# A change to a kernel

A Trainium2 kernel in raw Bass. Each change is traced through the code before it is run; then its result is given, and at the end why.

## The reference

~~~python
import numpy as np
import jax
import jax.numpy as jnp
def _softmax(x, axis=-1):
    return jax.nn.softmax(x, axis=axis)
def _gelu(x):
    return jax.nn.gelu(x, approximate=True)
def _silu(x):
    return jax.nn.silu(x)
def _sigmoid(x):
    return jax.nn.sigmoid(x)
def _layernorm(x, axis=-1, eps=1e-05):
    m = jnp.mean(x, axis=axis, keepdims=True)
    v = jnp.var(x, axis=axis, keepdims=True)
    return (x - m) / jnp.sqrt(v + eps)
def _scatter_add(tgt, idx, src, axis=0):
    return tgt.at[idx].add(src)
def _segment_sum(src, seg, n):
    return jax.ops.segment_sum(src, seg, n)
kernel_name = 'mk_adj_preln_d1_adj_r2_e3f1a6'
def setup_inputs(seed: int=0):
    np.random.seed(seed)
    _w = jnp.asarray
    def _rec_inputs():
        import jax
        import jax.numpy as jnp
        _gk = jax.random.key(seed)
        x = 0.5001 + 0.2887 * jax.random.normal(jax.random.fold_in(_gk, 1), (8192, 64), jnp.float32)
        _a = jax.random.bernoulli(jax.random.fold_in(_gk, 2), 0.000244141, (8192, 8192))
        _a = jnp.logical_or(_a, jnp.eye(8192, dtype=bool))
        _af = _a.astype(jnp.float32)
        _af = _af * jax.random.uniform(jax.random.fold_in(_gk, 3), (8192, 8192), jnp.float32, 0.05, 1)
        adj = _af
        return (x, adj)
    x, adj = _rec_inputs()
    def _L0_gnn_setup():
        import jax, jax.numpy as jnp
        import numpy as np
        N = 5000
        DIM = 64
        F_CONST = 1.0
        B_CONST = 0.1
        R_CONST = 0.01
        key = jax.random.key(seed)
        k1, k2 = jax.random.split(key)
        t = jnp.zeros((1,), dtype=jnp.float32)
        x = jax.random.uniform(k1, (N, DIM), dtype=jnp.float32)
        A = jax.random.uniform(k2, (N, N), dtype=jnp.float32)
        return {'t': t, 'x': x, 'A': A}
    _L0_gnn_all = _L0_gnn_setup()
    _L0_gnn_in = {k: v for k, v in _L0_gnn_all.items() if k in ('t',)}
    del _L0_gnn_all
    return {'x': x, 'adj': adj, 'L0_gnn_t': _L0_gnn_in['t']}
def reference(x, adj, L0_gnn_t):
    import jax
    import jax.numpy as jnp
    def _L0_gnn_ref(t, x, A):
        import jax, jax.numpy as jnp
        import numpy as np
        N = 5000
        DIM = 64
        F_CONST = 1.0
        B_CONST = 0.1
        R_CONST = 0.01
        Ax = A @ x
        outer = R_CONST * jnp.sum(x * Ax, axis=1, keepdims=True)
        return F_CONST - B_CONST * x - outer
    h = jnp.maximum(_layernorm(x, axis=-1), 0.0)
    x = x + _L0_gnn_ref(L0_gnn_t, h, adj)
    return x
_drawn_inputs = setup_inputs
def setup_inputs(seed=0):
    import zlib
    import numpy as np
    out = dict(_drawn_inputs(seed))
    spreads = {}
    factors = {}
    for name, (base, spread) in spreads.items():
        noise = np.random.default_rng([zlib.crc32(name.encode()), seed]).standard_normal(out[name].shape)
        drawn = base * np.exp(spread * noise) if base else spread * noise
        out[name] = jnp.asarray(drawn.astype(out[name].dtype))
    for name, factor in factors.items():
        out[name] = (out[name] * factor).astype(out[name].dtype)
    return out
~~~

## The kernel

This version passes the check below.

~~~python
import concourse.bass as bass
from concourse import mybir
from contextlib import ExitStack
def gnn_layer(nc: bass.Bass, x: bass.AP, adj: bass.AP, out: bass.AP):
    fp32 = mybir.dt.float32
    fp32r = mybir.dt.float32r
    i32 = mybir.dt.int32
    ALU = mybir.AluOpType
    ACT = mybir.ActivationFunctionType
    AX = mybir.AxisListType
    F_CONST, B_CONST, R_CONST, EPS = 1.0, 0.1, 0.01, 1e-5
    HI_MASK = -4096
    P = 128
    N, D = x.shape
    R = 8
    NB = N // (P * R)
    NT = NB * R
    SLOTS = 4
    NI = NT // SLOTS
    RB = R // SLOTS
    HC = N // 2
    BANK = 512
    BANKS = 8
    BUFS = [(0, 3), (3, 3), (6, 2)]
    NP = len(BUFS) * N // (BANKS * BANK)
    RP = SLOTS * NP
    def piece_banks(u):
        return BUFS[u % len(BUFS)]
    def piece_columns(u):
        first, n = piece_banks(u)
        return u // len(BUFS) * BANKS * BANK + first * BANK, n * BANK
    NQ = 4
    QB = NB // NQ
    QT = QB * R
    NU = NT // 4
    UQ = NU // NQ
    PARTS = 2
    PT = QT // PARTS
    PU = UQ // PARTS
    TB = 2
    PIECES = [piece_columns(u)[1] for u in range(NP)]
    HALVES = [sum(PIECES[:3]), sum(PIECES[3:])]
    TAIL = [HALVES] * (2 * SLOTS - 1) + [[sum(PIECES[:2]), sum(PIECES[2:4]), PIECES[4], PIECES[5]]]
    TAIL_LOADS = [[(sum(widths[:i]), w) for i, w in enumerate(widths)] for widths in TAIL]
    NW = NT - len(TAIL)
    x_v = x.rearrange("(b p r) d -> p b (r d)", p=P, r=R)
    out_v = out.rearrange("(b p r) d -> p b (r d)", p=P, r=R)
    adj_v = adj.rearrange("(b p r) c -> b r p c", p=P, r=R)
    ctx = ExitStack()
    with ctx:
        def sb(name, shape, dt):
            return ctx.enter_context(nc.sbuf_tensor(name, shape, dt))
        def sem(name):
            return ctx.enter_context(nc.semaphore(name))
        adj_rows = sb("adj_rows", [P, SLOTS, N], fp32)
        hT = sb("hT", [P, N], fp32r)
        weights = sb("weights", [P, 2, 2, P], fp32r)
        base = sb("base", [P, NB, R * D], fp32)
        h = sb("h", [P, NQ, QT, D], fp32)
        hilo = sb("hilo", [P, 2, PT, 2, D], fp32)
        total = sb("total", [P, NQ, QT], fp32)
        squares = sb("squares", [P, NQ, QT], fp32)
        std = sb("std", [P, NQ, QT], fp32)
        rstd = sb("rstd", [P, NQ, QT], fp32)
        newton = sb("newton", [P, NQ, QT], fp32)
        eps = sb("eps", [P, 2], fp32)
        ident = sb("ident", [P, P], fp32)
        partial = sb("partial", [P, NT, NP], fp32)
        unread = sb("unread", [P, NP], fp32)
        outer = sb("outer", [P, R], fp32)
        gram = ctx.enter_context(nc.psum_tensor("gram", [P, BANKS * BANK], fp32))
        def sq(q):
            return gram[:, q % 2 * QT * D:(q % 2 + 1) * QT * D].rearrange("p (t d) -> p t d", d=D)
        def bank(n):
            b = BANKS - TB + n % TB
            return gram[:, b * BANK:(b + 1) * BANK]
        x_loaded = [sem(f"x_loaded{q}") for q in range(NQ)]
        adj_loaded = [sem(f"adj_loaded{s}") for s in range(SLOTS)]
        piece_loaded = [[sem(f"piece_loaded{k}_{j}") for j in range(max(len(TAIL[k]), len(TAIL[k + SLOTS])))]
                        for k in range(SLOTS)]
        ident_zeroed = sem("ident_zeroed")
        ident_ready = sem("ident_ready")
        eps_ready = sem("eps_ready")
        dve_step = sem("dve_step")
        centred = sem("centred")
        squared = sem("squared")
        squares_summed = sem("squares_summed")
        std_ready = sem("std_ready")
        split = sem("split")
        decay_ready = sem("decay_ready")
        base_ready = sem("base_ready")
        transposed = sem("transposed")
        hT_ready = sem("hT_ready")
        weights_ready = sem("weights_ready")
        gram_ready = sem("gram_ready")
        gram_used = sem("gram_used")
        outer_ready = sem("outer_ready")
        out_ready = sem("out_ready")
        last_begun = sem("last_begun")
        last_ready = sem("last_ready")
        stored = sem("stored")
        block = ctx.enter_context(nc.Block())
        @block.sync
        def _(sp):
            def load(b, r, first=0, end=N):
                sp.dma_start(adj_rows[:, r % SLOTS, first:end],
                             adj_v[b, r, :, first:end]).then_inc(adj_loaded[r % SLOTS], 16)
            def slot_used(b, r, pieces):
                sp.wait_ge(gram_used, (b * RB + (r // SLOTS - 1)) * RP + (r % SLOTS * NP + pieces))
            for q in range(NQ):
                sp.dma_start(base[:, q * QB:(q + 1) * QB, :], x_v[:, q * QB:(q + 1) * QB, :]).then_inc(x_loaded[q], 16)
            for r in range(SLOTS):
                load(0, r)
            for r in range(SLOTS, R):
                slot_used(0, r, NP // 2)
                load(0, r, 0, HC)
                slot_used(0, r, NP)
                load(0, r, HC, N)
            with sp.Fori(1, NB - 1) as b:
                for r in range(R):
                    slot_used(b, r, NP)
                    load(b, r)
            for r in range(R):
                slot_used(NB - 1, r, NP)
                t = NT - R + r
                if t < NW:
                    load(NB - 1, r)
                else:
                    for j, (c, w) in enumerate(TAIL_LOADS[t - NW]):
                        sp.dma_start(adj_rows[:, r % SLOTS, c:c + w],
                                     adj_v[NB - 1, r, :, c:c + w]).then_inc(piece_loaded[r % SLOTS][j], 16)
            for b in range(NB - 1):
                sp.wait_ge(out_ready, (b + 1) * R)
                sp.dma_start(out_v[:, b, :], base[:, b, :]).then_inc(stored, 16)
            for first, end in ((0, R - 4), (R - 4, R - 2)):
                sp.wait_ge(out_ready, NT - R + end)
                sp.dma_start(out_v[:, NB - 1, first * D:end * D],
                             base[:, NB - 1, first * D:end * D]).then_inc(stored, 16)
        @block.gpsimd
        def _(pool):
            nc.gpsimd.memset(ident[:, :], 0.0).then_inc(ident_zeroed, 1)
            pool.wait_ge(ident_zeroed, 1)
            nc.gpsimd.affine_select(out=ident[:, :], in_=ident[:, :], compare_op=ALU.not_equal, fill=1.0, base=0,
                                    pattern=[[-1, P]], channel_multiplier=1).then_inc(ident_ready, 1)
            pool.wait_ge(split, PARTS * NQ)
            for q in range(NQ):
                nc.gpsimd.tensor_scalar(h[:, q, :, :], h[:, q, :, :], -B_CONST, F_CONST,
                                        ALU.mult, ALU.add).then_inc(decay_ready, 1)
                pool.wait_ge(decay_ready, q + 1)
                b_q = base[:, q * QB:(q + 1) * QB, :].rearrange("p b (r d) -> p (b r) d", r=R)
                nc.gpsimd.tensor_tensor(b_q, b_q, h[:, q, :, :], ALU.add).then_inc(base_ready, 1)
        @block.vector
        def _(dve):
            steps = [0]
            def chain(ins):
                steps[0] += 1
                ins.then_inc(dve_step, 1)
                dve.wait_ge(dve_step, steps[0])
            def over_features(a):
                return a.unsqueeze(2).to_broadcast([P, QT, D])
            def centre(q):
                x_q = base[:, q * QB:(q + 1) * QB, :].rearrange("p b (r d) -> p (b r) d", r=R)
                dve.wait_ge(x_loaded[q], 16)
                chain(nc.vector.reduce_sum(total[:, q, :], x_q, AX.X))
                nc.vector.scalar_tensor_tensor(out=h[:, q, :, :], in0=over_features(total[:, q, :]), scalar=1.0 / D,
                                               in1=x_q, op0=ALU.mult, op1=ALU.subtract).then_inc(centred, 1)
            def sum_squares(q):
                dve.wait_ge(squared, q + 1)
                nc.vector.reduce_sum(squares[:, q, :], sq(q), AX.X).then_inc(squares_summed, 1)
            def normalise(q):
                dve.wait_ge(std_ready, q + 1)
                dve.wait_ge(squares_summed, q + 1)
                y, t = rstd[:, q, :], newton[:, q, :]
                chain(nc.vector.reciprocal(y, std[:, q, :]))
                chain(nc.vector.scalar_tensor_tensor(out=t, in0=squares[:, q, :], scalar=D * EPS, in1=y,
                                                     op0=ALU.add, op1=ALU.mult))
                chain(nc.vector.scalar_tensor_tensor(out=t, in0=t, scalar=0.5 / D, in1=y, op0=ALU.mult, op1=ALU.mult))
                chain(nc.vector.scalar_tensor_tensor(out=t, in0=t, scalar=1.5, in1=y, op0=ALU.subtract, op1=ALU.mult))
                chain(nc.vector.scalar_tensor_tensor(out=h[:, q, :, :], in0=h[:, q, :, :], scalar=0.0,
                                                     in1=over_features(t), op0=ALU.min, op1=ALU.mult))
                for k in range(PARTS):
                    part = q * PARTS + k
                    if part >= 2:
                        dve.wait_ge(transposed, PU * (part - 1))
                    h_k = h[:, q, k * PT:(k + 1) * PT, :]
                    hi = hilo[:, part % 2, :, 0, :]
                    lo = hilo[:, part % 2, :, 1, :]
                    chain(nc.vector.tensor_single_scalar(hi.bitcast(i32), h_k.bitcast(i32), HI_MASK, ALU.bitwise_and))
                    nc.vector.tensor_tensor(lo, h_k, hi, ALU.subtract).then_inc(split, 1)
            nc.vector.memset(eps[:, :], EPS).then_inc(eps_ready, 1)
            centre(0)
            centre(1)
            sum_squares(0)
            for q in range(NQ):
                if q + 2 < NQ:
                    centre(q + 2)
                if q + 1 < NQ:
                    sum_squares(q + 1)
                normalise(q)
            def sum_columns(k, c, w, accum):
                a = adj_rows[:, k, c:c + w]
                products = gram[:, c % (BANKS * BANK):c % (BANKS * BANK) + w]
                return nc.vector.scalar_tensor_tensor(out=a, in0=a, scalar=-R_CONST, in1=products,
                                                      op0=ALU.mult, op1=ALU.mult, accum_out=accum)
            def sum_row_tile(i, k):
                for u in range(NP):
                    dve.wait_ge(gram_ready, i * RP + (k * NP + u + 1))
                    c, w = piece_columns(u)
                    sum_columns(k, c, w, partial[:, i * SLOTS + k, u:u + 1]).then_inc(gram_used, 1)
            for k in range(SLOTS):
                dve.wait_ge(adj_loaded[k], 16)
                sum_row_tile(0, k)
            with dve.Fori(1, NI - 2) as i:
                for k in range(SLOTS):
                    dve.wait_ge(adj_loaded[k], i * 16 + 32)
                    sum_row_tile(i, k)
            def piece_landed(k, c):
                for j, (first, _) in enumerate(TAIL_LOADS[k]):
                    if first == c:
                        uses = 1 if k < SLOTS or j >= len(TAIL[k - SLOTS]) else 2
                        dve.wait_ge(piece_loaded[k % SLOTS][j], 16 * uses)
            for k in range(len(TAIL)):
                for u in range(NP):
                    c, w = piece_columns(u)
                    piece_landed(k, c)
                    dve.wait_ge(gram_ready, (NW + k) * NP + u + 1)
                    sum_columns(k % SLOTS, c, w, partial[:, NW + k, u:u + 1]).then_inc(gram_used, 1)
            dve.wait_ge(gram_used, NT * NP)
            dve.wait_ge(out_ready, NT)
            y = base[:, NB - 1, (R - 1) * D:R * D]
            last_sum = partial[:, NT - 1, NP - 1:NP].to_broadcast([P, D])
            nc.vector.tensor_tensor(y, last_sum, y, ALU.add).then_inc(last_ready, 1)
        @block.tensor
        def _(pe):
            def gram_piece(k, u):
                c, w = piece_columns(u)
                for s in range(2):
                    for j in range(0, w, BANK):
                        out_j = gram[:, (c + j) % (BANKS * BANK):(c + j) % (BANKS * BANK) + BANK]
                        ins = nc.tensor.matmul(out_j, weights[:, k % 2, s, :], hT[:, c + j:c + j + BANK],
                                               start=(s == 0), stop=(s == 1))
                ins.then_inc(gram_ready, 1)
            def transpose(n):
                part = n // PU
                if n % PU == 0:
                    pe.wait_ge(split, part + 1)
                if n >= TB:
                    pe.wait_ge(hT_ready, n - TB + 1)
                for r in range(4):
                    rows = hilo[:, part % 2, n % PU * 4 + r, :, :].rearrange("p s d -> p (s d)")
                    ins = nc.tensor.transpose(bank(n)[:, r * P:(r + 1) * P], rows, ident[:, :])
                ins.then_inc(transposed, 1)
            pe.wait_ge(ident_ready, 1)
            for n in range(2 * UQ):
                transpose(n)
            pe.wait_ge(squares_summed, NQ)
            pe.wait_ge(weights_ready, 1)
            pe.wait_ge(hT_ready, UQ)
            gram_piece(0, 0)
            for n in range(2 * UQ, 3 * UQ):
                transpose(n)
            pe.wait_ge(hT_ready, 2 * UQ)
            gram_piece(0, 1)
            for n in range(3 * UQ, NU):
                transpose(n)
            pe.wait_ge(hT_ready, NU)
            gram_piece(0, 2)
            def buffer_free(i, m):
                pe.wait_ge(gram_used, i * RP + (m - 2))
            def second_half(i, k):
                for u in range(NP // 2, NP):
                    buffer_free(i, k * NP + u)
                    gram_piece(k, u)
            def first_half(i, k):
                pe.wait_ge(weights_ready, i * SLOTS + (k + 1))
                for u in range(NP // 2):
                    buffer_free(i, k * NP + u)
                    gram_piece(k, u)
            with pe.Fori(0, NI - 1) as i:
                for k in range(SLOTS):
                    second_half(i, k)
                    first_half(i, k + 1)
            for k in range(SLOTS):
                second_half(NI - 1, k)
                if k + 1 < SLOTS:
                    first_half(NI - 1, k + 1)
        @block.scalar
        def _(act):
            def square(q):
                act.wait_ge(centred, q + 1)
                if q >= 2:
                    act.wait_ge(squares_summed, q - 1)
                nc.scalar.activation(sq(q), h[:, q, :, :], ACT.Square).then_inc(squared, 1)
            def root(q):
                act.wait_ge(squares_summed, q + 1)
                nc.scalar.activation(std[:, q, :], squares[:, q, :], ACT.Sqrt, scale=1.0 / D,
                                     bias=eps[:, 0:1]).then_inc(std_ready, 1)
            def take_hT(n):
                act.wait_ge(transposed, n + 1)
                b, first = n * 4 // R, n * 4 % R
                src = bank(n).rearrange("k (r p) -> k p r", r=4)
                dst = hT[:, b * P * R:(b + 1) * P * R].rearrange("k (p r) -> k p r", r=R)[:, :, first:first + 4]
                nc.scalar.copy(dst, src).then_inc(hT_ready, 1)
            def lay_weights(b, r):
                rows = hT[:, :].rearrange("k (b p r) -> k b r p", r=R, p=P)
                nc.scalar.copy(weights[:, r % 2, 0, :], rows[:, b, r, :])
                nc.scalar.copy(weights[0:D, r % 2, 1, :], rows[D:2 * D, b, r, :])
                nc.scalar.copy(weights[D:2 * D, r % 2, 1, :], rows[0:D, b, r, :]).then_inc(weights_ready, 1)
            act.wait_ge(eps_ready, 1)
            nc.scalar.activation(eps[:, 1:2], eps[:, 1:2], ACT.Sqrt)
            square(0)
            square(1)
            root(0)
            square(2)
            root(1)
            for n in range(2):
                take_hT(n)
            square(3)
            for n in range(2, UQ):
                take_hT(n)
            root(2)
            act.wait_ge(hT_ready, UQ)
            lay_weights(0, 0)
            for n in range(UQ, 2 * UQ):
                take_hT(n)
            root(3)
            for n in range(2 * UQ, NU):
                take_hT(n)
            act.wait_ge(hT_ready, NU)
            lay_weights(0, 1)
            def finish(b, r):
                act.wait_ge(gram_used, b * (R * NP) + (r + 1) * NP)
                nc.scalar.activation(unread[:, 0:NP], partial[:, b * R + r, :], ACT.Copy,
                                     accum_out=outer[:, r:r + 1]).then_inc(outer_ready, 1)
                act.wait_ge(outer_ready, b * R + (r + 1))
                y = base[:, b, r * D:(r + 1) * D]
                nc.scalar.activation(y, y, ACT.Identity, bias=outer[:, r:r + 1]).then_inc(out_ready, 1)
            def store(b, first, end):
                act.dma_start(out_v[:, b, first * D:end * D], base[:, b, first * D:end * D]).then_inc(stored, 16)
            def next_weights(b, r):
                act.wait_ge(gram_ready, b * (R * NP) + (r - 1) * NP)
                lay_weights(b, r)
            for r in range(1, R):
                if r == 1:
                    act.wait_ge(base_ready, 1)
                else:
                    next_weights(0, r)
                if r >= 2:
                    finish(0, r - 2)
            act.wait_ge(base_ready, NQ)
            with act.Fori(1, NB) as b:
                for r in range(R):
                    next_weights(b, r)
                    if r < 2:
                        finish(b - 1, r + R - 2)
                    else:
                        finish(b, r - 2)
            finish(NB - 1, R - 2)
            act.wait_ge(out_ready, NT - 1)
            store(NB - 1, R - 2, R - 1)
            y = base[:, NB - 1, (R - 1) * D:R * D]
            act.wait_ge(gram_used, NT * NP - 2)
            nc.scalar.activation(unread[:, 0:NP - 2], partial[:, NT - 1, 0:NP - 2], ACT.Copy,
                                 accum_out=outer[:, R - 1:R]).then_inc(outer_ready, 1)
            act.wait_ge(outer_ready, NT)
            nc.scalar.activation(y, y, ACT.Identity, bias=outer[:, R - 1:R]).then_inc(last_begun, 1)
            act.wait_ge(last_begun, 1)
            act.wait_ge(gram_used, NT * NP - 1)
            nc.scalar.activation(y, y, ACT.Identity, bias=partial[:, NT - 1, NP - 2:NP - 1]).then_inc(out_ready, 1)
            act.wait_ge(last_ready, 1)
            store(NB - 1, R - 1, R)
            act.wait_ge(stored, 16 * (NB + 3))
def kernel(x, adj, L0_gnn_t):
    import numpy as np
    import concourse.bacc as bacc
    from concourse.bass_utils import run_bass_kernel_spmd
    nc = bacc.Bacc("TRN2", target_bir_lowering=False, num_devices=1)
    arrays = {"x": np.ascontiguousarray(x), "adj": np.ascontiguousarray(adj)}
    ins = [nc.dram_tensor(name, a.shape, mybir.dt.from_np(a.dtype), kind="ExternalInput").ap()
           for name, a in arrays.items()]
    out = nc.dram_tensor("out", arrays["x"].shape, mybir.dt.float32, kind="ExternalOutput").ap()
    gnn_layer(nc, *ins, out)
    result = run_bass_kernel_spmd(nc, [arrays], core_ids=[0])
    return result.results[0]["out"]
~~~

## The check

Each version is built for the chip and then run in the instruction-level simulator with its race detector on. The run must end, and the outputs must be finite and agree with the reference within bounds. A version can fail by a data race, a semaphore race, a deadlock, NaN or inf, wrong values, a read of memory that it has not written, or a refusal by the build. The simulator fills memory that was never written with NaN and refuses most reads of bytes that still belong to an earlier tile.

## Change 1, to the kernel above

~~~diff
--- before.py
+++ after.py
@@ -12,7 +12,7 @@
     HI_MASK = -4096
     P = 128
     N, D = x.shape
-    R = 8
+    R = 16
     NB = N // (P * R)
     NT = NB * R
     SLOTS = 4
~~~

### Trace

1. Hunk by hunk. The only hunk changes `R = 8` to `R = 16`. With N = 8192, P = 128, D = 64 this alters NB (8 to 4), RB (2 to 4), QB (2 to 1), the shapes of `base` and `outer`, the row views, every `range(R)` and the split-load loop `range(SLOTS, R)`. NT = 64, NI = 16, NP = 6, RP = 24, QT = 16, NU = 16, UQ = 4, PU = 2 and NW = 56 keep their values.

2. Space. In bytes per partition: `adj_rows` 131072, `hT` 32768, `weights` 2048, `base` 16384, `h` 16384, `hilo` 8192, five statistics 1280, `eps` 8, `ident` 512, `partial` 1536, `unread` 24, `outer` 64. The sum is 210272 against about 212992 usable (the Trainium skill's SBUF page gives about 208 KiB). Growth is 32 bytes, so it fits.

3. Does the layout of `hT` still agree? In `take_hT(n)`, `b, first = n * 4 // R, n * 4 % R` gives n = 0: (0, 0), n = 3: (0, 12), n = 4: (1, 0), n = 15: (3, 12). Each b covers 2048 columns. `gram_piece(0, 0)` reads columns 0..1535 after `hT_ready` >= 4, which completes block 0; piece 1 reads up to 3071 after 8, which covers 4096. `lay_weights(0, 0)` reads block 0 after 4. All are covered.

4. Scalar and store counts. `finish` in block 0 begins after `base_ready` >= 1, and q = 0 is exactly block 0 when QB = 1. `gram_used` waits of `b * 96 + (r + 1) * 6` are consistent. `stored` gets 3 + 2 + 2 = 7 increments, and NB + 3 = 7. This part closes.

5. Sync loads of block 0. Rows 0..3 give each `adj_loaded[s]` 16. Then `for r in range(SLOTS, R)` now runs r = 4..15, not 4..7, and each trip issues two loads, `load(0, r, 0, HC)` and `load(0, r, HC, N)`, each with `.then_inc(adj_loaded[r % SLOTS], 16)`. For slot 0: after row 0, 16; row 4, 32 then 48; row 8, 64 then 80; row 12, 96 then 112. Block 1 then adds 16 per row: row 16 gives 128.

6. Vector waits. `dve.wait_ge(adj_loaded[k], i * 16 + 32)`: i = 1 asks 48, i = 2 asks 64, i = 3 asks 80, i = 4 asks 96, i = 13 asks 240. The constant 32 allows for exactly one split group. At R = 8 that group was i = 1 alone, and i = 2 at 64 was then a complete load.

7. Does another line protect i = 2? The wait for 64 needs one of the two halves of row 8. The halves are issued after `gram_used` >= 27 and >= 30; both are reached while the Vector queue is still in rows 4 and 5, so both DMAs can be in flight before the wait, on the same semaphore. The Trainium skill's DMA page says completion is not FIFO per issuing engine and that two DMAs in flight sharing one semaphore can fill a count between them. So 64 can be met by the first half, by the second, or by a mixture, and the increment to 80 is not ordered with the wait. `gram_ready` orders only the products in PSUM, not the adjacency rows. Nothing closes it.

8. Data behind it. Row tile i = 2 then reads and overwrites `adj_rows[:, 0, 4096:8192]` at u = 3..5 with the second half's write unordered. At i = 3 the wait for 80 asks only for row 8's halves, so row 12's load is wholly unordered. From i = 4 on, the wait stays 32 behind: 96 asked, 128 complete. At the last trip i = 13, 240 is asked and 272 is complete.

9. Deadlock? Every wait asks for less than arrives, so none starves. The tail uses `piece_loaded`: t = 48 + r, r < 8 loads whole rows, r = 8..15 uses pieces with the TAIL index 0..7, as intended.

10. Timing may hide the stale bytes: row 8 could land before the Vector engine gets there, since it trails by three rows. A checker of ordering would still see the ambiguous wait.

11. Weighing. The certain fault is `adj_loaded` counted for one split group while three exist. It is met first at the wait for 64 at i = 2, k = 0, which different increments can meet; the data race on the second half follows a few pieces later in the same row. The forecast is a semaphore race, with a data race as the close alternative.

Verdict before the run: it fails with a semaphore race (chance of passing: 3 in 100).

### Result

The version failed with a semaphore race.

~~~text
SemaphoreRace: DVE (I-2167) waits for semaphore $104 adj_loaded0 >= 64, which can be met by SP (I-77) (incremented it to 64) and also by SP (I-79) (incremented it to 80): on hardware the wait may pass after either.
~~~

## Trying a fix

Steps 5 to 7 found it: SP's I-77 and I-79 are row 8's two halves, raising adj_loaded0 to 64 and 80, while DVE's I-2167 at i = 2 wants 64. Only rows 4 to 7 may be split; later rows need one load each, which the rolled wait's constant 32 assumes.

~~~diff
--- before.py
+++ after.py
@@ -112,9 +112,12 @@
             for r in range(SLOTS):
                 load(0, r)
-            for r in range(SLOTS, R):
+            for r in range(SLOTS, 2 * SLOTS):
                 slot_used(0, r, NP // 2)
                 load(0, r, 0, HC)
                 slot_used(0, r, NP)
                 load(0, r, HC, N)
+            for r in range(2 * SLOTS, R):
+                slot_used(0, r, NP)
+                load(0, r)
             with sp.Fori(1, NB - 1) as b:
                 for r in range(R):
~~~

Slot 0 now counts 16, 48, 64, 80, then 96 for row 16, exactly `i * 16 + 32` from i = 1 to i = 13, which ends at 240. Each whole load follows `slot_used` for all six pieces, hence the previous wait on its slot. No space is added, and the store total stays 7. The remaining risk is a fault hidden in the wider blocks' layout or weight reuse; the recounted indices agree, so a pass is expected. Chance of passing: 91 in 100.

The patched version passed the check.

The run confirms that splitting rows 4 to 7 alone brings `adj_loaded` back into line with the Vector waits; the patched version was not run on a chip. The patch cures the fault. It gives up the early refill of the first half in rows 8 to 15, but keeps `R = 16`. "Only rows 4 to 7 may be split" holds for loads counted on `adj_loaded`; rows 56 to 63 are split too, on `piece_loaded`.

## Why change 1 failed

The rule is in the message: a wait that different increments can meet does not say which load has landed. The Trainium skill's DMA page adds that completion is not FIFO per issuing engine. At R = 8 the wait at i = 1 counted both halves, and `slot_used` held each later load of a slot behind the wait before it.

A chip could be harmed: by the code, the wait can pass with columns 4096 to 8191 still unloaded, and from i = 4 the count asked stays 32 short. Not run there.

The trace in hindsight. Steps 5 to 7 decided it, by setting the count of each slot against the Vector wait's formula.

Step 9 is wrong in one word: not every wait asks for less than arrives, since the wait for 48 at i = 1 asks for exactly what has arrived by then, and the last wait on `stored` for exactly its total; none starves all the same. Recounted: the space sum 210272, `slot_used` thresholds 27 and 30, 240 asked against 272 complete at i = 13, and seven `stored` increments all hold.

Step 8's second fault, unordered adjacency data in rows 8 and 12 and the lag of 32 afterwards, has the same cause and is absent from the patched version, where the counts match. Its pass also settles the doubts on space, `hT` layout and store counts for that version in the simulator.

To carry over. When a constant that bounds a loop grows, recount the increments per semaphore for every trip of that loop against each wait's formula, above all where one trip issues two DMAs on the same semaphore and the formula holds a fixed offset for them.
